# A change to a kernel

A Trainium2 kernel in raw Bass. Each change is traced through the code before it is run; then its result is given, and at the end why.

## The inputs

From the reference program:

~~~python
kernel_name = 'mk_seq_preln_d1_jaxref_r8_61decb'
_drawn_inputs = setup_inputs
def setup_inputs(seed: int=0):
    np.random.seed(seed)
    _w = jnp.asarray
    def _L0_attn_setup():
        import jax, jax.numpy as jnp
        import numpy as np
        import math
        NH, NKV, D = (32, 8, 128)
        def _alibi_slopes(n):
            cp2 = 2 ** math.floor(math.log2(n))
            base = 2.0 ** (-8.0 / cp2)
            slopes = base ** np.arange(1, cp2 + 1, dtype=np.float32)
            if cp2 != n:
                extra_base = 2.0 ** (-4.0 / cp2)
                extra = extra_base ** np.arange(1, 1 + 2 * (n - cp2), 2, dtype=np.float32)
                slopes = np.concatenate([slopes, extra])
            return slopes.astype(np.float32)
        key = jax.random.key(seed)
        k1, k2, k3 = jax.random.split(key, 3)
        B, S, H = (4, 128, 512)
        qkv_out = NH * D + 2 * NKV * D
        return {'hidden_states': jax.random.normal(k1, (B, S, H), jnp.float32) * 0.02, 'w_qkv': jax.random.normal(k2, (H, qkv_out), jnp.float32) * 0.02, 'w_o': jax.random.normal(k3, (NH * D, H), jnp.float32) * 0.02}
    _L0_attn_in = _L0_attn_setup()
    def _L0_ffn_setup():
        import jax, jax.numpy as jnp
        import numpy as np
        IN_F = 512
        OUT_F = 512
        N_CLUSTERS = 64
        THRESHOLD = 0.01
        TEMPERATURE = 0.1
        BATCH, SEQ = (4, 256)
        key = jax.random.key(seed)
        k1, k2, k3, k4, k5 = jax.random.split(key, 5)
        s = 1.0 / np.sqrt(IN_F)
        return {'input': jax.random.normal(k1, (BATCH, SEQ, IN_F), dtype=jnp.float32), 'weight': jax.random.normal(k2, (OUT_F, IN_F), dtype=jnp.float32) * s, 'bias': jax.random.uniform(k3, (OUT_F,), dtype=jnp.float32, minval=-s, maxval=s), 'centroids': jax.random.normal(k4, (N_CLUSTERS, IN_F), dtype=jnp.float32) * s, 'assignments': jax.random.randint(k5, (OUT_F,), 0, N_CLUSTERS, dtype=jnp.int32)}
    _L0_ffn_in = _L0_ffn_setup()
    _d = {'L0_attn_hidden_states': _L0_attn_in['hidden_states'], 'L0_attn_w_qkv': _L0_attn_in['w_qkv'], 'L0_attn_w_o': _L0_attn_in['w_o'], 'L0_ffn_weight': _L0_ffn_in['weight'], 'L0_ffn_bias': _L0_ffn_in['bias'], 'L0_ffn_centroids': _L0_ffn_in['centroids'], 'L0_ffn_assignments': _L0_ffn_in['assignments']}
    _x0 = _d['L0_attn_hidden_states']
    _d['L0_attn_hidden_states'] = jax.random.normal(jax.random.fold_in(jax.random.key(seed), 1), (8, 256, 512), dtype=_x0.dtype)
    del _x0
    return _d
def setup_inputs(seed=0):
    import zlib
    import numpy as np
    out = dict(_drawn_inputs(seed))
    spreads = {}
    factors = {'L0_ffn_bias': 3.354}
    for name, (base, spread) in spreads.items():
        noise = np.random.default_rng([zlib.crc32(name.encode()), seed]).standard_normal(out[name].shape)
        drawn = base * np.exp(spread * noise) if base else spread * noise
        out[name] = jnp.asarray(drawn.astype(out[name].dtype))
    for name, factor in factors.items():
        out[name] = (out[name] * factor).astype(out[name].dtype)
    return out
~~~

## The kernel

This version passes the check below. Parts that the changes do not touch are left out, as marked.

~~~python
from contextlib import ExitStack
import concourse.bass as bass
from concourse import mybir
ALU = mybir.AluOpType
ACT = mybir.ActivationFunctionType
F32 = mybir.dt.float32
F32R = mybir.dt.float32r
BF16 = mybir.dt.bfloat16
I32 = mybir.dt.int32
AX_X = mybir.AxisListType.X
AX_XY = mybir.AxisListType.XY
P = 128
BATCH, SEQ, HID = 8, 256, 512
NH, NKV, D = 32, 8, 128
HPG = NH // NKV
TOK = BATCH * SEQ
TILES = TOK // P
NC = HID // P
UT = 512
QUADS = TOK // UT
TPQ = UT // P
UNITS = NKV * QUADS
QKV_W = (HPG + 2) * D
# ... lines 24 to 27 left out
CLUSTERS = 64
# ... lines 29 to 31 left out
PROJ_OUTS = 6
CHUNKS = 6
PAIRS = 4
# ... lines 35 to 37 left out
BLK = 32
QTILES = 4
def build(nc, x_in, w_qkv, w_o, w_ffn, b_ffn, cents, assign, out):
    ctx = ExitStack()
    with ctx:
        def sem(name):
            return ctx.enter_context(nc.semaphore(name))
        def sb(name, shape, dt, where=ctx):
            return where.enter_context(nc.sbuf_tensor(name, shape, dt))
# ... lines 47 to 65 left out
        raw = sb("raw", [P, 2, QKV_W], F32, att)
        wqkv_hi = sb("wqkv_hi", [P, NC, QKV_W], F32R, att)
        wqkv_lo = sb("wqkv_lo", [P, NC, QKV_W], F32R, att)
        wo_hi = sb("wo_hi", [P, HPG, HID], F32R, att)
        wo_lo = sb("wo_lo", [P, HPG, HID], F32R, att)
        qT_hi = sb("qT_hi", [P, HPG, UT], F32R, att)
        qT_lo = sb("qT_lo", [P, HPG, UT], F32R, att)
# ... lines 73 to 78 left out
        whole = ExitStack()
        ring_whole = sb("ring_whole", [P, RING, 512], F32, whole)
        whole.close()
        ring = sb("ring", [P, RING, 512], F32R, att)
        early = ExitStack()
        early_x = sb("early_x", [P, TPQ, HID], F32, early)
        early.close()
        oT_hi = sb("oT_hi", [P, 3, 512], F32R, att)
        oT_lo = sb("oT_lo", [P, 3, 512], F32R, att)
        bias = sb("bias", [P, HPG, SEQ], F32, att)
        dist = sb("dist", [P, SEQ], F32, att)
# ... lines 90 to 94 left out
        wT_hi, wT_lo = xnT[:, 1, 0], xnT[:, 1, 1]
# ... lines 96 to 100 left out
        w_raw = sb("w_raw", [P, NC, HID], F32, ffn)
        c_raw = sb("c_raw", [P, 2 * NC, CLUSTERS], F32, ffn)
        assigned = sb("assigned", [CLUSTERS, HID], F32, ffn)
        sb("gap", [P, 20 * 256], F32, ffn)
        selected = sb("selected", [P, TILES * HID], F32, ffn)
        cT = sb("cT", [P, NC, 2, CLUSTERS], F32R, ffn)
# ... lines 107 to 114 left out
        ps = ctx.enter_context(nc.psum_tensor("ps", [P, 8, 512], F32))
        PJ = (0, 1)
        TR = (2, 3)
# ... lines 118 to 126 left out
        wc_loaded = sem("wc_loaded")
        bias_loaded = sem("bias_loaded")
        stored = sem("stored")
        pool_step = sem("pool_step")
        pool_marks = sem("pool_marks")
        ident_ready = sem("ident_ready")
        dist_sq = sem("dist_sq")
        raw_split = sem("raw_split")
# ... lines 135 to 140 left out
        qkv_mm = sem("qkv_mm")
# ... lines 142 to 153 left out
        qkv_hi_done = sem("qkv_hi_done")
        pT_hi_done = sem("pT_hi_done")
# ... lines 156 to 162 stand in the diff
        dve_step = sem("dve_step")
        w_last_lo = sem("w_last_lo")
# ... lines 165 to 171 left out
        ln_lo_done = sem("ln_lo_done")
# ... lines 173 to 180 left out
        oT_lo_done = sem("oT_lo_done")
# ... lines 182 to 189 left out
        v_turned = sem("v_turned")
        v_out = sem("v_out")
# ... lines 192 to 198 stand in the diff
        last_step = sem("last_step")
        last_ready = sem("last_ready")
# ... lines 201 to 203 left out
        def first_raw(c):
            at = (QUADS - 1) * TPQ * HID + (c - 2) * QKV_W
            return raw[:, c, :] if c < 2 else acc[:, at:at + QKV_W]
# ... lines 207 to 240 left out
        def out_bank(u, k):
            return (PJ[1], SC[1], PJ[0], SC[0])[k] if isinstance(u, int) and u == UNITS else PJ[k % 2]
        FIRST_SC = (TR[1], SC[0], SC[1], PV[0], PV[1], SC[0])
        def is_first(u):
            return isinstance(u, int) and u == 0
        def is_second(u):
            return isinstance(u, int) and u == 1
# ... lines 248 to 254 stand in the diff
        STORES = ((0, 4), (4, 4), (8, 4), (12, 2), (14, 1))
        def rows(q, j=0, n=TPQ):
            return bass.ds(q * (TPQ * HID) + j * HID, n * HID)
        def ffn_x(p):
            return (x3T_hi, x3T_lo) if p == QUADS - 1 else (x2T_hi, x2T_lo)
        def ln_part(quad, part, j):
            if isinstance(quad, int) and quad == LAST:
                return (x3T_hi, x3T_lo)[part][:, :, j * P:(j + 1) * P]
            if isinstance(quad, int):
                return xnT[:, quad, part, :, j * P:(j + 1) * P]
            flat = xnT[:].rearrange("p q s c t -> p (q s c t)")
            at = quad * (2 * NC * UT) + part * (NC * UT)
# ... lines 267 to 269 left out
        def head_slices(e):
            b, part = e // 3, e % 3
# ... lines 272 to 276 left out
        def chunk_of(c):
            b, part = c // 3, c % 3
# ... lines 279 to 286 left out
        def pv_view(u, k):
# ... lines 288 to 290 left out
            return bank.rearrange("p (i h c) -> p h i c", i=P // BLK, h=HPG)
        def oT_view(u, part, k):
            tile = part[:, k % 3, :]
            if by_tail(u, LAST_CHUNK[k]):
                return tile
            return tile.rearrange("p (h i c) -> p h i c", i=P // BLK, h=HPG)
# ... lines 297 to 299 left out
            return ps[:, LAST_LOGITS, :].rearrange("p (t s c) -> p t s c", t=TPQ, s=2)
        def by_tail(u, c):
            return isinstance(u, int) and u == UNITS and c >= 3
        def ln_tile(L, j):
            if stats_by_act(L):
                return early_x[:, j, :]
            if j < PROB_TILES:
                return prob[:, j, :]
            if isinstance(L, int) and L == 0:
                return vT[:]
            if isinstance(L, int) and L >= 6:
# ... lines 311 to 313 left out
        def _(sp):
            def load_qkv(g, c):
                rows = w_qkv[c * P:(c + 1) * P, :]
                slot, done = first_raw(c), first_loaded[c]
                sp.dma_start(slot[:, 0:HPG * D], rows[:, bass.ds(g * (HPG * D), HPG * D)]).then_inc(done, 16)
                sp.dma_start(slot[:, HPG * D:HPG * D + D], rows[:, bass.ds(g * D + NH * D, D)]).then_inc(done, 16)
                sp.dma_start(slot[:, HPG * D + D:QKV_W], rows[:, bass.ds(g * D + (NH + NKV) * D, D)]).then_inc(done, 16)
            def load_o(g, h):
                rows = w_o[bass.ds(g * (HPG * D) + h * D, D), :]
                sp.dma_start(raw[:, h % 2, 0:HID], rows).then_inc(first_o_loaded[h % 2], 16)
            for t in range(TPQ):
                sp.dma_start(acc[:, t * HID:(t + 1) * HID], x_in[t * P:(t + 1) * P, :]).then_inc(tile_loaded[t], 16)
# ... lines 326 to 332 left out
            for h in range(2):
                sp.wait_ge(raw_split, h + 1)
                load_o(0, h)
            sp.wait_ge(raw_split, NC)
# ... lines 337 to 371 left out
            def last_qkv(g, c):
                sp.wait_ge(raw_split, g * (2 * NC) + c - 1)
                rows = w_qkv[c * P:(c + 1) * P, :]
                kv = rows[:, NH * D:].rearrange("p (a n) -> p a n", a=2)[:, :, bass.ds(g * D, D)]
                sp.dma_start(raw[:, c % 2, 0:HPG * D], rows[:, bass.ds(g * (HPG * D), HPG * D)]).then_inc(last_loaded[c % 2], 16)
                sp.dma_start(raw[:, c % 2, HPG * D:QKV_W].rearrange("p (a n) -> p a n", a=2), kv).then_inc(last_loaded[c % 2], 16)
# ... lines 378 to 408 left out
            for h in range(2, HPG):
                sp.wait_ge(raw_split, NC + h - 1)
# ... lines 411 to 432 left out
            sp.wait_ge(qkv_mm, PROJ_OUTS * (UNITS - QUADS + 1))
            sp.dma_start(w_raw[:], w_ffn.rearrange("(t p) d -> p t d", p=P)).then_inc(wc_loaded, 16)
            sp.dma_start(c_raw[:, 0:NC, :], cents.rearrange("(t p) n -> p t n", p=P)).then_inc(wc_loaded, 16)
            sp.dma_start(assigned[:].bitcast(I32),
                         assign.rearrange("(a n) -> a n", a=1).broadcast_to([CLUSTERS, HID])).then_inc(assign_loaded, 16)
            sp.wait_ge(raw_split, 2 * NC * NKV)
            sp.dma_start(bias_bc[:], b_ffn.rearrange("(a n) -> a n", a=1).broadcast_to([P, HID])).then_inc(bias_loaded, 16)
# ... lines 440 to 442 left out
            last = UNITS - 1
# ... lines 444 to 454 left out
            for t, n in STORES:
                sp.wait_ge(final, t + n)
                sp.dma_start(out[t * P:(t + n) * P, :].rearrange("(t p) d -> p t d", p=P),
                             acc[:, t * HID:(t + n) * HID].rearrange("p (t d) -> p t d", t=n)).then_inc(stored, 16)
            for half in range(2):
                cols = slice(half * (HID // 2), (half + 1) * (HID // 2))
                sp.wait_ge(final, TILES + half)
                sp.dma_start(out[(TILES - 1) * P:, cols], acc[:, (TILES - 1) * HID + cols.start:(TILES - 1) * HID + cols.stop]).then_inc(stored, 16)
            sp.wait_ge(stored, 16 * (len(STORES) + 2))
        @block.gpsimd
        def _(pool):
            pool.sem_inc(pT_lo_done, CHUNKS)
            pool.memset(ident[:], 0.0).then_inc(pool_step, 1)
# ... lines 468 to 470 left out
            pool.iota(dist[:], [[-1, SEQ]], base=P, channel_multiplier=1,
                      allow_small_or_imprecise_dtypes=True).then_inc(pool_step, 1)
            pool.wait_ge(pool_step, 2)
            pool.affine_select(out=ident[:], in_=ident[:], compare_op=ALU.not_equal, fill=1.0, base=0,
                               pattern=[[-1, P]], channel_multiplier=1).then_inc(ident_ready, 1)
# ... lines 476 to 487 stand in the diff
                pool.dma_start(raw[:, c % 2, 0:HPG * D], rows[:, bass.ds(g * (HPG * D), HPG * D)]).then_inc(raw_loaded[c % 2], 16)
                pool.dma_start(raw[:, c % 2, HPG * D:QKV_W].rearrange("p (a n) -> p a n", a=2), kv).then_inc(raw_loaded[c % 2], 16)
            def load_o(g, h):
                pool.dma_start(raw[:, h % 2, 0:HID], w_o[bass.ds(g * (HPG * D) + h * D, D), :]).then_inc(raw_loaded[h % 2], 16)
            def load_after(g, n):
                pool.wait_ge(raw_split, g * (2 * NC) + n + 1)
                if n + 2 < 2 * NC:
                    load_o(g, n + 2 - NC)
                else:
                    load_qkv(g + 1, n + 2 - 2 * NC)
            def split_qkv(g):
                for c in range(NC):
# ... lines 500 to 503 left out
                        pool.wait_ge(raw_loaded[c % 2], g * 64 - 32)
# ... lines 505 to 516 stand in the diff
                                   ALU.subtract).then_inc(pT_lo_done, 1)
            def sum_scores(u, b):
                pool.wait_ge(s_in[b], u * 16 + 16)
                pool.wait_ge(bias_ready, group_count(u))
                by_head = score_tile(b).rearrange("p (i h c) -> p h i c", i=P // BLK, h=HPG)
                pool.tensor_tensor(by_head, by_head, bias[:, :, P:SEQ].rearrange("p h (i c) -> p h i c", c=BLK),
                                   ALU.add).then_inc(scores_summed, 1)
            def pT_lo_first(u):
                pT_lo_part(u, 0)
                sum_scores(u - 1, 1)
                pT_lo_part(u, 1)
                pT_lo_part(u, 2)
            def v_lo_part(u):
                pool.wait_ge(v_hi_done, u + 1)
                pool.tensor_tensor(v_lo[:].rearrange("p t (a e) -> p a t e", a=P // BLK),
                                   vT[:].rearrange("p (a t e) -> p a t e", a=P // BLK, t=TPQ),
                                   v_hi[:].rearrange("p t (a e) -> p a t e", a=P // BLK).bitcast(F32),
                                   ALU.subtract).then_inc(v_lo_done, 1)
            def plain_body(u):
                pT_lo_first(u)
                for c in range(3, CHUNKS):
                    pT_lo_part(u, c)
                v_lo_part(u)
                sum_scores(u, 0)
            def group(g, last):
# ... lines 542 to 544 left out
                pool.sem_inc(pool_marks, 1)
                pool.tensor_scalar(bias[:], bias[:], ALIBI_BASE ** HPG, 1.0, ALU.mult, ALU.mult).then_inc(bias_ready, 1)
                load_after(g, 2)
                load_after(g, 3)
                for c in range(3, CHUNKS):
                    pT_lo_part(u, c)
                v_lo_part(u)
                sum_scores(u, 0)
                pool.wait_ge(wo_mm, g * (4 * QUADS) + 4)
                split_o(g, 0)
# ... lines 555 to 565 stand in the diff
                pT_lo_part(u + 1, 5)
                if not last:
                    load_after(g, 2 * NC - 2)
# ... lines 569 to 574 stand in the diff
                    for c in range(3, CHUNKS):
                        pT_lo_part(u + 3, c)
                    pool.wait_ge(qkv_mm, (g + 1) * (PROJ_OUTS * QUADS))
                    split_qkv(g + 1)
            SETUP = 2 - NC
            pool.wait_ge(ln_ready, TPQ)
            for c in range(NC - 1):
                pool.wait_ge(w_hi_done, c + 1)
                split(first_raw(c), wqkv_hi[:, c, :], wqkv_lo[:, c, :], None)
            pool.wait_ge(raw_split, NC - 1)
            pool.wait_ge(w_last_lo, 1)
            pool.sem_inc(raw_split, 1)
# ... lines 587 to 596 left out
            pool.wait_ge(dist_sq, 3 + HPG)
            pool.sem_inc(bias_ready, 1)
# ... lines 599 to 604 left out
            pool.wait_ge(raw_split, 2 * NC)
            pool.sem_inc(wo_ready, 1)
# ... lines 607 to 617 left out
            pool.wait_ge(qkv_mm, PROJ_OUTS * QUADS)
            split_qkv(1)
            with pool.Fori(1, NKV - 1) as g:
                group(g, False)
            group(NKV - 1, True)
            def with_bias(p, j):
                at = rows(p, j, 1)
                if p < 2:
                    pool.wait_ge(hits_done, p + 1)
                    pool.tensor_scalar(selected[:, at], bias_bc[:], selects(p)[:, j:j + 1], 1.0, ALU.mult,
                                       ALU.mult).then_inc(bias_scaled, 1)
# ... lines 629 to 633 left out
            plain_body(UNITS - 1)
            with_bias(1, 0)
            with_bias(1, 1)
# ... lines 637 to 644 stand in the diff
                    with_bias(p, j)
        @block.scalar
        def _(act):
            act.sem_inc(pT_hi_done, CHUNKS)
            act.sem_inc(oT_hi_done, QTILES)
            act.sem_inc(cl_exp_done, 1)
# ... lines 651 to 653 left out
            def ln_sums(L):
                act.wait_ge(x_loaded[L], 16)
                for j in range(TPQ):
                    ins = act.activation(ring_whole[:, j, :], acc[:, rows(L, j, 1)], ACT.Copy, accum_out=sums[:, j:j + 1])
                ins.then_inc(sums_done, 1)
            def ln_squares(L):
                act.wait_ge(sums_done, 1)
                act.activation(negmean[:], sums[:], ACT.Copy, scale=-1.0 / HID).then_inc(means_done, 1)
                act.wait_ge(means_done, 1)
                for j in range(TPQ):
                    ins = act.activation(ring_whole[:, j, :], acc[:, rows(L, j, 1)], ACT.Square, bias=negmean[:, j:j + 1],
                                         accum_out=squares[:, j:j + 1])
# ... lines 666 to 671 stand in the diff
                act.wait_ge(qkv_mm, u * PROJ_OUTS + i + 1)
                src = ps[:, proj_bank(u, i), :]
                if i == 0:
                    ins = act.activation(kT[:, :, 0, :], src.rearrange("p (t k) -> p t k", t=TPQ), ACT.Copy)
                else:
                    ins = act.activation(qT_hi[:, i - 1, :], src, ACT.Copy, scale=SCALE)
                ins.then_inc(qkv_hi_done, 1)
            def pT_hi_part(u, c):
                act.wait_ge(pv_mm, u * CHUNKS + c - 1)
                if by_tail(u, c):
                    act.wait_ge(tail_pT_mm, c - 2)
                    source = ps[:, TR[c % 2], :]
                else:
                    act.wait_ge(p_in[c], u * 16)
                    source = whole_slot(c)
                act.activation(pT_hi[:, c % 2, :], source, ACT.Copy).then_inc(pT_hi_done, 1)
            def oT_hi_part(u, k):
                act.wait_ge(pv_mm, u * CHUNKS + LAST_CHUNK[k] + 1)
                act.activation(oT_view(u, oT_hi, k), pv_view(u, k), ACT.Copy).then_inc(oT_hi_done, 1)
# ... lines 691 to 696 left out
            def normalise(u, pair):
                act.wait_ge(rinv_done, u * PAIRS + pair + 1)
                b = pair // 2
                last = isinstance(u, int) and u == UNITS - 1 and pair == PAIRS - 1
# ... lines 701 to 707 left out
            def v_hi_part(u):
                act.wait_ge(v_in, u * 16 + (16 + 16 * (P // BLK) if isinstance(u, int) and u == UNITS - 1 else 16))
                act.wait_ge(pv_mm, u * CHUNKS + CHUNKS)
                act.activation(v_hi[:].rearrange("p t (a e) -> p a t e", a=P // BLK),
                               vT[:].rearrange("p (a t e) -> p a t e", a=P // BLK, t=TPQ), ACT.Copy).then_inc(v_hi_done, 1)
            def copy_logits(p):
                act.wait_ge(logitT_mm, p + 1)
                act.activation(logitT[:], ps[:, logit_bank(p), :], ACT.Copy).then_inc(logitT_copied, 1)
# ... lines 716 to 722 left out
            def copy_low():
                act.wait_ge(logit_mm, QUADS)
                act.activation(logitT[:, 0:TPQ * CLUSTERS].rearrange("p (t c) -> p t c", t=TPQ), last_logits()[:, :, 1, :],
                               ACT.Copy).then_inc(low_copied, 1)
# ... lines 727 to 817 left out
            def first_w_hi(c):
                act.wait_ge(first_loaded[c], 48)
                act.activation(wqkv_hi[:, c, :], first_raw(c), ACT.Copy).then_inc(w_hi_done, 1)
# ... lines 821 to 831 left out
            body(0, True, False, 1, 1)
            second_unit(1)
# ... lines 834 to 845 stand in the diff
            exps(u - 1, 3)
            exps(u - 1, 4)
# ... lines 848 to 858 stand in the diff
            oT_hi_part(u, 2)
            ln_root(6)
            oT_hi_part(u, 3)
# ... lines 862 to 873 left out
        def _(dve):
# ... lines 875 to 879 left out
            dve.sem_inc(oT_lo_done, QTILES)
            dve.sem_inc(added, QTILES)
# ... lines 882 to 885 left out
            def ln_var(L):
                if stats_by_act(L):
                    dve.wait_ge(squares_done, 1)
                    dve.tensor_scalar(rs[:, 0, :], squares[:], 1.0 / HID, LN_EPS, ALU.mult, ALU.add).then_inc(var_ready, 1)
                    return
                dve.wait_ge(ln_step, ln_base(L) + 1)
                dve.sem_inc(dve_marks, 1)
# ... lines 893 to 909 left out
            def ln_apply(L, j, quad, u=None):
                if isinstance(u, int) and u == UNITS:
                    dve.wait_ge(tail_pT_mm, 3 if j == 0 else 2)
                elif u is not None and j == 0:
                    dve.wait_ge(p_turned, u * CHUNKS - 3)
                elif u is not None and j < PROB_TILES:
                    dve.wait_ge(p_turned, u * CHUNKS - 1)
                if not (isinstance(L, int) and L == 0):
                    dve.wait_ge(ln_mm, L * TPQ - TPQ + j + 1)
                    if j >= PROB_TILES and not stats_by_act(L) and not (isinstance(L, int) and L >= 6):
                        dve.wait_ge(ln_mm, L * TPQ + 1)
                if stats_by_act(L):
                    dve.tensor_scalar(ln_tile(L, j), acc[:, rows(quad, j, 1)], negmean[:, j:j + 1], rs[:, 5, j:j + 1],
                                      ALU.add, ALU.mult).then_inc(ln_ready, 1)
                else:
                    dve.tensor_scalar(ln_tile(L, j), acc[:, rows(quad, j, 1)], meanvar[:, j, 0:1], rs[:, 5, j:j + 1],
# ... lines 926 to 931 stand in the diff
                dve.wait_ge(qkv_hi_done, u * (PROJ_OUTS - 1) + i + 1)
                src = ps[:, proj_bank(u, i), :]
                if i == 0:
                    ins = dve.tensor_tensor(kT[:, :, 1, :], src.rearrange("p (t k) -> p t k", t=TPQ),
                                            kT[:, :, 0, :].bitcast(F32), ALU.subtract)
                else:
                    ins = dve.scalar_tensor_tensor(qT_lo[:, i - 1, :], src, SCALE, qT_hi[:, i - 1, :].bitcast(F32),
                                                   ALU.mult, ALU.subtract)
                ins.then_inc(qk_lo_done, 1)
            def turn_v(u):
                dve.wait_ge(qkv_mm, u * PROJ_OUTS + PROJ_OUTS)
                dve.wait_ge(v_lo_done, u)
                dve.wait_ge(p_turned, u * CHUNKS)
                dve.transpose(vT[:].rearrange("p (b t e) -> p t b e", b=P // BLK, t=TPQ),
                              ps[:, proj_bank(u, PROJ_OUTS - 1), :].rearrange("p (t b c) -> p t b c", t=TPQ, b=P // BLK)).then_inc(v_turned, 1)
            def turn_scores(u, b):
# ... lines 948 to 953 left out
                dve.transpose(score_tile(b).rearrange("p (j h c) -> p h j c", h=HPG, c=BLK),
                              ps[:, score_bank(u, 3 * b), :].rearrange("p (h r j) -> p h j r", h=HPG, j=P // BLK)).then_inc(keys_turned, 1)
            def turn(v, c):
# ... lines 957 to 964 left out
                if qt == 0:
                    source = score_tile(b).rearrange("p (j h c) -> p h j c", j=P // BLK, h=HPG)
                else:
                    source = prob[:, 1:3, :].rearrange("p t (e k) -> p (t e) k", e=2)[:, :, kt * P:(kt + 1) * P]
                    source = source.rearrange("p h (j c) -> p h j c", c=BLK)
                dve.transpose(whole_slot(c).rearrange("p (j h c) -> p h j c", h=HPG, c=BLK), source).then_inc(p_turned, 1)
            def tail_pT_lo_part(c):
                dve.wait_ge(pT_hi_done, UNITS * CHUNKS + c + 1)
                dve.wait_ge(pv_mm, UNITS * CHUNKS + (1 if c == CHUNKS - 1 else c - CHUNKS + 1))
                dve.tensor_tensor(ring_slot(c), ps[:, TR[c % 2], :], pT_hi[:, c % 2, :].bitcast(F32),
                                  ALU.subtract).then_inc(tail_pT_lo, 1)
            def oT_lo_part(u, k):
                dve.wait_ge(oT_hi_done, u * QTILES + k + 1)
                dve.tensor_tensor(oT_view(u, oT_lo, k), pv_view(u, k), oT_view(u, oT_hi, k).bitcast(F32),
                                  ALU.subtract).then_inc(oT_lo_done, 1)
# ... lines 980 to 983 left out
            def add_bias(u, e):
                b, part = e // 3, e % 3
# ... lines 986 to 991 left out
                dve.wait_ge(s_mm, u * BIASED + 3 * b + part + 2)
                dve.sem_inc(dve_marks, 1)
# ... lines 994 to 1003 left out
            def invert_sums(u, pair):
                dve.wait_ge(exp_done, u * BIASED + (2, 3, 5, 6)[pair])
                at = slice(pair * HPG, (pair + 1) * HPG)
# ... lines 1007 to 1009 left out
            def cluster_bias(p):
# ... lines 1011 to 1014 left out
                dve.tensor_scalar(cl_bias[:], cl_nmax[:], INV_TEMP, None, ALU.mult).then_inc(cl_max_done, 1)
            def cluster_hits(p):
# ... lines 1017 to 1019 left out
                for j in range(TPQ):
# ... lines 1021 to 1026 stand in the diff
                                  cl_exp[:].rearrange("p (t c) -> p c t", c=CLUSTERS), AX_X, ALU.max).then_inc(ffn_step, 1)
                ffn_wait(p, 4)
                dve.sem_inc(hits_done, 1)
            def last_max():
# ... lines 1031 to 1037 left out
                dve.tensor_scalar(cl_bias[:], cl_nmax[:], INV_TEMP, None, ALU.mult).then_inc(cl_max_done, 1)
            def last_cluster_hits():
                dve.wait_ge(cl_exp_done, QUADS + 1)
                dve.tensor_scalar(cl_rinv[:], cl_sum[:], THRESHOLD, None, ALU.mult).then_inc(last_step, 1)
# ... lines 1042 to 1049 left out
                dve.sem_inc(hits_done, 1)
            def dense_part(p, quad, j):
# ... lines 1052 to 1054 left out
                dve.scalar_tensor_tensor(selected[:, at], ps[:, dense_bank(p, j), :], selects(p)[:, j:j + 1], selected[:, at],
                                         ALU.mult, ALU.add).then_inc(dense_out, 1)
            def body(u, proj, attn, L=None, quad=None, source=None, p=None, lag=2):
                for i in range(PROJ_OUTS + lag - 2):
# ... lines 1059 to 1074 left out
                    if proj and i == PROJ_OUTS - 1:
# ... lines 1076 to 1078 left out
                    if attn:
# ... lines 1080 to 1085 left out
                        if i - lag in (1, 2):
                            oT_lo_part(u, i - lag - 1)
                    if L is not None and attn:
                        if i == 1:
                            ln_scale(L)
                            ln_apply(L, 0, source, u)
# ... lines 1092 to 1101 stand in the diff
                            ln_stats_of(L, source, 1)
                        elif i == 1:
                            ln_stats_of(L, source, 2)
                            ln_stats_of(L, source, 3)
                            ln_var(L)
                        elif i == 2:
                            ln_scale(L)
                            ln_apply(L, 0, source)
                        elif i == 3:
                            ln_apply(L, 1, source)
                            ln_apply(L, 2, source)
                        else:
                            if i == 4:
                                ln_apply(L, 3, source)
                            for j in ln_tiles_at(u, i):
                                ln_lo(L, j, quad)
                if is_first(u):
# ... lines 1119 to 1136 left out
                    ln_lo(2, 0, 2)
                    ln_lo(2, 1, 2)
                    turn(u, 2)
# ... lines 1140 to 1149 stand in the diff
                    add_bias(u, 0)
                    add_bias(u, 1)
                    invert_sums(u, 0)
                add_out(u, 1)
                if p is not None:
                    cluster_bias(p)
                    if p == 1:
# ... lines 1157 to 1162 stand in the diff
                    add_bias(u, 1)
                if p == 0:
                    dense_part(p, source, 1)
                if p is not None:
# ... lines 1167 to 1172 left out
                if p == 0:
                    dense_part(p, source, 2)
# ... lines 1175 to 1217 left out
            dve.sem_inc(dense_out, TPQ)
# ... lines 1219 to 1225 left out
            for j in range(TPQ):
                ln_lo(0, j, 0)
            dve.wait_ge(w_hi_done, NC)
            dve.tensor_tensor(wqkv_lo[:, NC - 1, :], first_raw(NC - 1), wqkv_hi[:, NC - 1, :].bitcast(F32),
                              ALU.subtract).then_inc(w_last_lo, 1)
            dve.wait_ge(dist_sqrt, 1)
            step(dve.reciprocal(bias[:, 1, :], bias[:, 0, :]))
            step(dve.tensor_tensor(bias[:, 2, :], bias[:, 1, :], dist[:], ALU.mult))
            step(dve.tensor_tensor(bias[:, 3, :], bias[:, 2, :], bias[:, 0, :], ALU.add))
            dve.tensor_scalar(dist[:], bias[:, 3, :], -0.5, None, ALU.mult).then_inc(dist_ready, 1)
            dve.wait_ge(x_loaded[1], 16)
            body(0, True, False, 1, 1, 1)
            dve.wait_ge(x_loaded[3], 16)
            second_unit(1)
# ... lines 1240 to 1250 stand in the diff
            dve.tensor_scalar(onehot[:], assigned[:], cluster_id[:], None, ALU.is_equal).then_inc(onehot_ready, 1)
            dve.wait_ge(bias_loaded, 16)
            body(UNITS - 2, True, True, 4, 0, 0, 0)
            body(UNITS - 1, True, True, 5, 0, 1, 1)
            u = UNITS
            def finish(t, n):
                at = slice(t * HID, (t + n) * HID)
                mask = ps[:, MASK_BANK, :].bitcast(I32).rearrange("p (a n) -> p a n", a=1).broadcast_to([P, n, HID])
# ... lines 1259 to 1263 left out
            find_max(u - 1, 1)
            dve.wait_ge(added, u * QTILES)
# ... lines 1266 to 1275 stand in the diff
            tail_pT_lo_part(4)
            ln_var(6)
            tail_pT_lo_part(5)
            oT_lo_part(u, 2)
# ... lines 1280 to 1287 left out
            oT_lo_part(u, 3)
            add_and_count(1)
            for j in range(TPQ):
                ln_lo(6, j, 0)
# ... lines 1292 to 1297 left out
            cluster_bias(2)
            for j in range(TPQ):
# ... lines 1300 to 1305 stand in the diff
            dve.wait_ge(sel_mm, 2)
            finish(0, 4)
# ... lines 1308 to 1320 left out
            for half in range(2):
                cols = slice(half * (HID // 2), (half + 1) * (HID // 2))
# ... lines 1323 to 1325 left out
                dve.scalar_tensor_tensor(selected[:, at], ps[:, (PV[1], TR[0])[half], cols], selects(3)[:, 3:4], selected[:, at],
                                         ALU.mult, ALU.add).then_inc(dense_out, 1)
# ... lines 1328 to 1330 left out
        def _(pe):
# ... lines 1332 to 1339 left out
            pe.sem_inc(pv_mm, CHUNKS)
            pe.sem_inc(wo_mm, QTILES)
# ... lines 1342 to 1346 left out
            def ln_transpose(L, j):
                pe.wait_ge(ln_ready, L * TPQ + j + 1)
                if stats_by_act(L):
                    if j == 0:
                        pe.wait_ge(scores_biased, 2)
                    elif j >= 2:
                        pe.wait_ge(ln_lo_done, L * TPQ + j - 1)
                elif not own_banks(L) and j == TPQ - 1:
                    pe.wait_ge(ln_lo_done, L * TPQ + 1)
                for c in range(NC):
                    ins = pe.transpose(ps[:, ln_bank(L, j), c * P:(c + 1) * P], ln_tile(L, j)[:, c * P:(c + 1) * P], ident[:])
                ins.then_inc(ln_mm, 1)
            def project_first():
                pe.wait_ge(ln_hi_done, TPQ)
                x_hi, x_lo = [lambda c, part=part: xnT[:, 0, part, c, :] for part in range(2)]
                cols = (HPG * D, 0)
# ... lines 1363 to 1373 left out
                for i in range(2):
                    for c in range(NC):
                        if i == 0:
# ... lines 1377 to 1393 stand in the diff
                for h in range(HPG):
                    col = (h % 2) * SEQ + kt * P
                    source = prob[:, 1 + h // 2, col:col + P] if qt else prob[:, 0, h * P:(h + 1) * P]
                    ins = pe.transpose(ps[:, TR[c % 2], h * P:(h + 1) * P], source, ident[:])
# ... lines 1398 to 1469 left out
            def dense(p, j, chunks=range(NC)):
                at = slice(j * P, (j + 1) * P)
                n = p * TPQ + j
                if 0 in chunks and n < FFN_TAIL:
                    pe.wait_ge(dense_out, n + 3)
                elif 0 in chunks and p == QUADS - 1 and j < 2:
                    pe.wait_ge(dense_out, n + 1)
                x_hi, x_lo = ffn_x(p)
                for c in chunks:
                    term = ((x_hi[:, c, at], x_lo[:, c, at]), (wT_hi[:, c, :], wT_lo[:, c, :]))
                    ins = three_pass(ps[:, dense_bank(p, j), :], [term], c == 0, c == NC - 1)
                if NC - 1 in chunks:
                    ins.then_inc(dense_mm, 1)
            def body(u, proj, attn, L=None, p=None, lag=2):
                for i in range(PROJ_OUTS + lag - 2):
                    if proj and i < PROJ_OUTS:
                        if i < 2:
                            if attn:
                                pe.wait_ge(added, u * QTILES + i - 1)
                        elif i > 2:
                            pe.wait_ge(qk_lo_done, 4 if is_first(u) and i == PROJ_OUTS - 1 else u * 5 + i - 2)
                        if not is_first(u) or i > 1:
                            project(u, i)
                        elif i == 0:
                            project_first()
                    if attn:
# ... lines 1496 to 1508 stand in the diff
                if attn:
# ... lines 1510 to 1516 left out
                if proj:
                    pe.wait_ge(qk_lo_done, u * 5 + 5)
                    if L is not None and attn:
                        pe.wait_ge(ln_lo_done, L * TPQ + 2)
                    scores_by_key(u, 0)
                if attn:
# ... lines 1523 to 1552 left out
                if attn:
                    pe.wait_ge(added, u * QTILES + 2)
                    project_out(u, 3)
                if p == 0:
                    dense(p, 3)
# ... lines 1558 to 1560 left out
            def second_unit(u):
                project(u, 0)
                ln_transpose(2, 0)
                ln_transpose(2, 1)
                project(u, 1)
                pe.wait_ge(keys_turned, 1)
                project(u, 2)
# ... lines 1568 to 1574 stand in the diff
                pe.wait_ge(keys_turned, 2)
# ... lines 1576 to 1584 stand in the diff
                pe.wait_ge(qk_lo_done, u * 5 + 5)
                project_out(u, 1)
# ... lines 1587 to 1652 left out
            dense(2, 0, (0, 1))
            transpose_logits(2)
            dense(2, 0, (2, 3))
            pe.wait_ge(added, u * QTILES + QTILES)
            for j in range(TPQ):
                ln_transpose(7, j)
            logits_by_token(3)
            dense(2, 1)
            dense(2, 2, (0, 1))
# ... lines 1662 to 1664 left out
                pe.matmul(any_hits, quad_hits[:, p * CLUSTERS:(p + 1) * CLUSTERS], ones[:], start=p == 0, stop=False)
            pe.wait_ge(last_ready, 1)
# ... lines 1667 to 1676 stand in the diff
            dense(3, 1)
            dense(3, 2)
# ... lines 1679 to 1682 left out
def kernel(**inputs):
# ... lines 1684 to 1688 left out
    for name in _INS:
        a = np.ascontiguousarray(inputs[name])
        if name == 'L0_attn_hidden_states':
            a = a.reshape(TOK, HID)
        elif name in ('L0_ffn_weight', 'L0_ffn_centroids'):
# ... lines 1694 to 1700 left out
~~~

## The check

Each version is built for the chip and then run in the instruction-level simulator with its race detector on. The run must end, and the outputs must be finite and agree with the reference within bounds. A version can fail by a data race, a semaphore race, a deadlock, NaN or inf, wrong values, a read of memory that it has not written, or a refusal by the build. The simulator fills memory that was never written with NaN and refuses most reads of bytes that still belong to an earlier tile. The race detector takes semaphore waits and drains, with what follows from them, as order. Queue order serves between TensorE's matmuls and transposes, except in the row-tile case below; on another engine it does not order a compute instruction's write after an earlier compute instruction's read, whatever the distance. It also counts as data races, when nothing orders them, two engines on one PSUM bank and 32-partition quadrant, reads included; two matmuls from different row tiles of one tiling mode into one bank and quadrant; and two Pool instructions in which different Q7 cores both read or both write the same 16 partitions, the cores being counted from each operand's start partition. A wait on an engine's compute instruction covers its earlier compute instructions. Most reads of SBUF or PSUM bytes last written under another tensor's name are refused, padding included.

## Change 1, to the kernel above

~~~diff
--- before.py
+++ after.py
@@ -156,7 +156,6 @@
         oT_hi_done = sem("oT_hi_done")
         exp_done = sem("exp_done")
         v_hi_done = sem("v_hi_done")
-        wT_hi_done = sem("wT_hi_done")
         logitT_copied = sem("logitT_copied")
         cl_exp_done = sem("cl_exp_done")
         low_copied = sem("low_copied")
@@ -192,7 +191,7 @@
         v_in = sem("v_in")
         v_lo_done = sem("v_lo_done")
         added = sem("added")
-        wT_lo_done = sem("wT_lo_done")
+        wT_done = sem("wT_done")
         cl_max_done = sem("cl_max_done")
         hits_done = sem("hits_done")
         dense_out = sem("dense_out")
@@ -248,7 +247,7 @@
         def ln_tiles_at(u, i):
             if u < 2:
                 return {4: (0, 1), 5: (2, 3)}.get(i, ())
-            return {3: (0,), 4: (1, 2), 5: (3,)}.get(i, ())
+            return {4: (0, 1, 2), 5: (3,)}.get(i, ())
         def score_bank(u, i):
             return FIRST_SC[i] if is_first(u) else SC[i % 2]
         MASK_BANK = PJ[1]
@@ -476,12 +475,29 @@
             pool.tensor_scalar(dist[:], dist[:], 1.0, None, ALU.max).then_inc(dist_sq, 1)
             pool.wait_ge(ident_ready, 1)
             pool.tensor_tensor(fold[:], ident[:, 0:CLUSTERS], ident[:, CLUSTERS:P], ALU.add).then_inc(ffn_consts, 1)
+            def split_hi(source, hi):
+                pool.sem_inc(pool_marks, 1)
+                pool.tensor_scalar(hi, source, 1.0, 1.0, ALU.mult, ALU.mult).then_inc(pool_step, 1)
+            def split_lo(source, hi, lo, count):
+                if count is not None:
+                    pool.wait_ge(pool_step, count)
+                else:
+                    pool.sem_inc(pool_marks, 1)
+                pool.tensor_tensor(lo, source, hi.bitcast(F32), ALU.subtract).then_inc(raw_split, 1)
             def split(source, hi, lo, count):
-                pool.sem_inc(pool_marks, 1)
                 if count is not None:
-                    pool.tensor_scalar(hi, source, 1.0, 1.0, ALU.mult, ALU.mult).then_inc(pool_step, 1)
-                    pool.wait_ge(pool_step, count)
-                pool.tensor_tensor(lo, source, hi.bitcast(F32), ALU.subtract).then_inc(raw_split, 1)
+                    split_hi(source, hi)
+                split_lo(source, hi, lo, count)
+            def split_dense(c):
+                pool.wait_ge(wc_loaded, 32)
+                pool.wait_ge(qkv_mm, PROJ_OUTS * (UNITS - 2))
+                if c < NC:
+                    source, hi, lo = w_raw[:, c, :], wT_hi[:, c, :], wT_lo[:, c, :]
+                else:
+                    source, hi, lo = c_raw[:, 0:NC, :], cT[:, :, 0, :], cT[:, :, 1, :]
+                split_hi(source, hi)
+                pool.wait_ge(pool_step, 2 * NC * NKV + SETUP + c + 1)
+                pool.tensor_tensor(lo, source, hi.bitcast(F32), ALU.subtract).then_inc(wT_done, 1)
             def load_qkv(g, c):
                 rows = w_qkv[c * P:(c + 1) * P, :]
                 kv = rows[:, NH * D:].rearrange("p (a n) -> p a n", a=2)[:, :, bass.ds(g * D, D)]
@@ -505,12 +521,17 @@
                     else:
                         pool.wait_ge(last_loaded[c % 2], g * 32)
                     split(raw[:, c % 2, :], wqkv_hi[:, c, :], wqkv_lo[:, c, :], g * (2 * NC) + SETUP + c + 1)
-            def split_o(g, h):
-                if isinstance(g, int) and g == 0:
+            def split_o(g, h, part=None):
+                if part == 1:
+                    pass
+                elif isinstance(g, int) and g == 0:
                     pool.wait_ge(first_o_loaded[h % 2], 16 * (h // 2 + 1))
                 else:
                     pool.wait_ge(raw_loaded[h % 2], g * 64 - 32 + 16 * (h // 2 + 1))
-                split(raw[:, h % 2, 0:HID], wo_hi[:, h, :], wo_lo[:, h, :], g * (2 * NC) + SETUP + NC + h + 1)
+                if part != 1:
+                    split_hi(raw[:, h % 2, 0:HID], wo_hi[:, h, :])
+                if part != 0:
+                    split_lo(raw[:, h % 2, 0:HID], wo_hi[:, h, :], wo_lo[:, h, :], g * (2 * NC) + SETUP + NC + h + 1)
             def pT_lo_part(u, c):
                 pool.wait_ge(pT_hi_done, u * CHUNKS + c + 1)
                 pool.tensor_tensor(ring_slot(c), whole_slot(c), pT_hi[:, c % 2, :].bitcast(F32),
@@ -555,11 +576,14 @@
                 load_after(g, NC)
                 pT_lo_part(u + 1, 0)
                 sum_scores(u, 1)
-                for h in range(1, HPG):
-                    pT_lo_part(u + 1, h)
-                    split_o(g, h)
-                    if h == 1:
-                        load_after(g, NC + 1)
+                pT_lo_part(u + 1, 1)
+                split_o(g, 1)
+                load_after(g, NC + 1)
+                pT_lo_part(u + 1, 2)
+                split_o(g, 2)
+                split_o(g, 3, 0)
+                pT_lo_part(u + 1, 3)
+                split_o(g, 3, 1)
                 pool.wait_ge(raw_split, g * (2 * NC) + 2 * NC)
                 pool.sem_inc(wo_ready, 1)
                 pT_lo_part(u + 1, 4)
@@ -569,6 +593,9 @@
                     load_after(g, 2 * NC - 1)
                 v_lo_part(u + 1)
                 sum_scores(u + 1, 0)
+                if last:
+                    for c in range(NC + 1):
+                        split_dense(c)
                 plain_body(u + 2)
                 if not last:
                     pT_lo_first(u + 3)
@@ -637,8 +664,8 @@
             pT_lo_part(UNITS, 0)
             pT_lo_part(UNITS, 1)
             sum_scores(UNITS - 1, 1)
+            pT_lo_part(UNITS, 2)
             with_bias(1, 2)
-            pT_lo_part(UNITS, 2)
             with_bias(1, 3)
             for p in range(2, QUADS):
                 for j in range(TPQ):
@@ -666,6 +693,8 @@
                 ins.then_inc(squares_done, 1)
             def ln_hi(L, j, quad):
                 act.wait_ge(ln_mm, L * TPQ + j + 1)
+                if isinstance(L, int) and L == QUADS and j == 0:
+                    act.wait_ge(wT_done, NC + 1)
                 act.activation(ln_part(quad, 0, j), ps[:, ln_bank(L, j), :].rearrange("p (c t) -> p c t", c=NC),
                                ACT.Copy).then_inc(ln_hi_done, 1)
             def proj_hi(u, i):
@@ -834,12 +863,6 @@
             body(2, True, True, 3, 3)
             with act.Fori(QUADS - 1, UNITS - 2) as u:
                 body(u, True, True)
-            act.wait_ge(wc_loaded, 32)
-            act.wait_ge(qkv_mm, PROJ_OUTS * (UNITS - 2))
-            for c in range(NC):
-                act.activation(wT_hi[:, c, :], w_raw[:, c, :], ACT.Copy).then_inc(wT_hi_done, 1)
-            act.wait_ge(raw_split, 2 * NC * NKV)
-            act.activation(cT[:, :, 0, :], c_raw[:, 0:NC, :], ACT.Copy).then_inc(wT_hi_done, 1)
             body(UNITS - 2, True, True, 4, 0, 0)
             body(UNITS - 1, True, True, 5, 0, 1)
             u = UNITS
@@ -848,11 +871,11 @@
             pT_hi_part(u, 0)
             pT_hi_part(u, 1)
             normalise(u - 1, 2)
+            pT_hi_part(u, 2)
             exps(u - 1, 5)
-            pT_hi_part(u, 2)
+            pT_hi_part(u, 3)
+            oT_hi_part(u, 0)
             normalise(u - 1, 3)
-            oT_hi_part(u, 0)
-            pT_hi_part(u, 3)
             oT_hi_part(u, 1)
             pT_hi_part(u, 4)
             pT_hi_part(u, 5)
@@ -926,6 +949,8 @@
                                       ALU.subtract, ALU.mult).then_inc(ln_ready, 1)
             def ln_lo(L, j, quad):
                 dve.wait_ge(ln_hi_done, L * TPQ + j + 1)
+                if isinstance(L, int) and L == QUADS and j == 0:
+                    dve.wait_ge(wT_done, NC + 1)
                 dve.tensor_tensor(ln_part(quad, 1, j), ps[:, ln_bank(L, j), :].rearrange("p (c t) -> p c t", c=NC),
                                   ln_part(quad, 0, j).bitcast(F32), ALU.subtract).then_inc(ln_lo_done, 1)
             def proj_lo(u, i):
@@ -1021,6 +1046,7 @@
                     e = cl_exp[:, j * CLUSTERS:(j + 1) * CLUSTERS]
                     ins = dve.tensor_scalar(e, e, cl_rinv[:, j:j + 1], THRESHOLD, ALU.mult, ALU.is_gt)
                 ins.then_inc(ffn_step, 1)
+            def cluster_any(p):
                 ffn_wait(p, 3)
                 dve.tensor_reduce(selects(p), cl_exp[:].rearrange("p (t c) -> p t c", t=TPQ), AX_X, ALU.max)
                 dve.tensor_reduce(quad_hits[:, bass.ds(p * CLUSTERS, CLUSTERS)],
@@ -1092,10 +1118,12 @@
                         elif i == 2:
                             ln_apply(L, 1, source, u)
                             ln_apply(L, 2, source, u)
-                        elif i == 3:
+                        elif i == 4:
                             ln_apply(L, 3, source, u)
-                        for j in ln_tiles_at(u, i - 1):
-                            ln_lo(L, j, quad)
+                            ln_lo(L, 0, quad)
+                        elif i == 5:
+                            ln_lo(L, 1, quad)
+                            ln_lo(L, 2, quad)
                     elif L is not None:
                         if i == 0:
                             ln_stats_of(L, source, 0)
@@ -1140,10 +1168,10 @@
                     ln_apply(2, 3, 2)
                     proj_lo(u + 1, 2)
                     return
+                if L is not None:
+                    ln_lo(L, 3, quad)
                 add_out(u, 0)
                 turn_scores(u, 0)
-                if L is not None:
-                    ln_lo(L, 3, quad)
                 oT_lo_part(u, 2)
                 oT_lo_part(u, 3)
                 if p is None:
@@ -1157,6 +1185,7 @@
                         add_bias(u, 0)
                         add_bias(u, 1)
                     cluster_hits(p)
+                    cluster_any(p)
                 if p == 0:
                     dense_part(p, source, 0)
                     add_bias(u, 0)
@@ -1240,11 +1269,6 @@
             body(2, True, True, 3, 3, 3)
             with dve.Fori(QUADS - 1, UNITS - 2) as u:
                 body(u, True, True)
-            for c in range(NC):
-                dve.wait_ge(wT_hi_done, c + 1)
-                dve.tensor_tensor(wT_lo[:, c, :], w_raw[:, c, :], wT_hi[:, c, :].bitcast(F32), ALU.subtract).then_inc(wT_lo_done, 1)
-            dve.wait_ge(wT_hi_done, NC + 1)
-            dve.tensor_tensor(cT[:, :, 1, :], c_raw[:, 0:NC, :], cT[:, :, 0, :].bitcast(F32), ALU.subtract).then_inc(wT_lo_done, 1)
             dve.wait_ge(ffn_consts, 3)
             dve.wait_ge(assign_loaded, 16)
             step(dve.tensor_copy(assigned[:], assigned[:].bitcast(I32)))
@@ -1266,10 +1290,10 @@
             ln_stats_of(6, 2, 0)
             invert_sums(u - 1, 3)
             ln_stats_of(6, 2, 1)
+            tail_pT_lo_part(3)
+            oT_lo_part(u, 0)
             dense_part(1, 1, 2)
             ln_stats_of(6, 2, 2)
-            oT_lo_part(u, 0)
-            tail_pT_lo_part(3)
             ln_stats_of(6, 2, 3)
             oT_lo_part(u, 1)
             dense_part(1, 1, 3)
@@ -1300,6 +1324,7 @@
                 ln_lo(7, j, LAST)
             cluster_hits(2)
             last_max()
+            cluster_any(2)
             last_cluster_hits()
             dve.wait_ge(sel_mm, 1)
             dve.tensor_scalar(cluster_sel[:], ps[0:CLUSTERS, PV[0], 0:P], 0.0, None, ALU.is_gt).then_inc(csel_ready, 1)
@@ -1377,17 +1402,18 @@
                             pe.wait_ge(*((raw_split, c + 1) if c < NC - 1 else (w_last_lo, 1)))
                         ins = one(i, c, wqkv_lo, x_hi, stop=c == NC - 1)
                     ins.then_inc(qkv_mm, 1)
-            def project(u, i):
+            def project(u, i, chunks=range(NC)):
                 col = HPG * D if i == 0 else (HPG + 1) * D if i == PROJ_OUTS - 1 else (i - 1) * D
                 flat = xnT[:].rearrange("p q s c t -> p (q s c t)")
                 at = [quad_of(u) * (2 * NC * UT) + n * UT for n in range(2 * NC)]
                 terms = [((wqkv_hi[:, c, col:col + D], wqkv_lo[:, c, col:col + D]),
                           (flat[:, bass.ds(at[c], UT)], flat[:, bass.ds(at[NC + c], UT)])) for c in range(NC)]
-                for c in range(NC):
+                for c in chunks:
                     if i == 0:
                         pe.wait_ge(raw_split, (u >> 2) * (2 * NC) + c + 1)
                     ins = three_pass(ps[:, proj_bank(u, i), :], terms[c:c + 1], c == 0, c == NC - 1)
-                ins.then_inc(qkv_mm, 1)
+                if NC - 1 in chunks:
+                    ins.then_inc(qkv_mm, 1)
             def transpose_probs(u, c):
                 b, qt, kt = chunk_of(c)
                 pe.wait_ge(probs_ready, u * PAIRS - PAIRS + pair_of(c) + 1)
@@ -1496,13 +1522,13 @@
                         if i == 1:
                             pe.wait_ge(v_lo_done, u)
                         if i == 1 and p is not None:
-                            pe.wait_ge(wT_lo_done, NC + 1)
+                            pe.wait_ge(wT_done, NC + 1)
                             pe.wait_ge(cl_exp_done, p + 1)
                             pe.wait_ge(dense_out, p * TPQ + TPQ)
                         if lag <= i < CHUNKS - 2 + lag:
                             apply_v(u, i - lag)
                     if L is not None:
-                        if attn and i == 3:
+                        if attn and i == 4:
                             pe.wait_ge(scores_biased, u * BIASED - 1)
                         for j in ln_tiles_at(u, i):
                             ln_transpose(L, j)
@@ -1568,7 +1594,6 @@
                 pe.wait_ge(qk_lo_done, u * 5 + 1)
                 project(u, 3)
                 ln_transpose(2, 2)
-                ln_transpose(2, 3)
                 pe.wait_ge(qk_lo_done, u * 5 + 2)
                 project(u, 4)
                 pe.wait_ge(v_lo_done, u)
@@ -1576,9 +1601,11 @@
                 pe.wait_ge(scores_biased, 4)
                 apply_v(u, 0)
                 pe.wait_ge(qk_lo_done, u * 5 + 3)
-                project(u, 5)
+                project(u, 5, (0, 1, 2))
                 apply_v(u, 1)
+                project(u, 5, (3,))
                 apply_v(u, 2)
+                ln_transpose(2, 3)
                 pe.wait_ge(qk_lo_done, u * 5 + 4)
                 pe.wait_ge(wo_ready, 1)
                 project_out(u, 0)
@@ -1667,10 +1694,11 @@
             for j in range(TPQ):
                 ins = pe.matmul(any_hits, last_hits[:, j * CLUSTERS:(j + 1) * CLUSTERS], ones[:], start=False, stop=j == TPQ - 1)
             ins.then_inc(sel_mm, 1)
+            dense(2, 2, (2,))
             pe.wait_ge(csel_ready, 1)
             pe.wait_ge(onehot_ready, 1)
             pe.matmul(ps[:, MASK_BANK, :], cluster_sel[:], onehot[:], start=True, stop=True).then_inc(sel_mm, 1)
-            dense(2, 2, (2, 3))
+            dense(2, 2, (3,))
             pe.wait_ge(cl_exp_done, QUADS)
             dense(2, 3)
             dense(3, 0)
~~~

### Trace

1. Hunks in order.
   - Semaphores `wT_hi_done` and `wT_lo_done` go; `wT_done` comes.
   - `ln_tiles_at` for u>=2 becomes `{4: (0, 1, 2), 5: (3,)}`.
   - Pool: `split` is cut into `split_hi`/`split_lo`; `split_dense` is new (w_raw, c_raw into wT, cT).
   - `split_o` gains `part`; the `group` loop is unrolled, with the hi half of head 3 earlier.
   - Pool: five `split_dense` calls in the last group; `pT_lo_part(UNITS, 2)` goes before `with_bias(1, 2)`.
   - ACT: `ln_hi` waits `wT_done`; the weight copies go; the tail is reordered.
   - DVE: `ln_lo` waits `wT_done`; `cluster_any` is cut off `cluster_hits`; `ln_apply(L, 3)` moves to i==4; `ln_lo(L, 3)` moves before `add_out`; the weight subtractions go; the tail is reordered; `last_max()` precedes `cluster_any(2)`.
   - PE: `project` takes chunks; new wait name; tile 0 moves to i==4; `ln_transpose(2, 3)` moves later; dense(2,2) is cut into (2,) and (3,).

2. Pool counts. `split_o(7, 3)` waits pool_step 56-2+4+3+1 = 62. `split_dense(c)` waits 64-2+c+1: 63 for c=0, 65 for c=2, 67 for c=4. Each `split_hi` adds one, and with `last` true no `split_qkv(8)` comes between. In `split_o(g, 3, 0)` then `split_o(g, 3, 1)`, the instruction between is `pT_lo_part`, which increments `pT_lo_done`. The count stays exact.

3. Head 3 early: could raw[:,1] be unloaded or wo_hi[:,3] still be read? `load_after(g, NC + 1)` has n=5 and issues load_o(g,3) before it; the hi half still waits raw_loaded at g*64-32+32. `pool.wait_ge(wo_mm, g * (4 * QUADS) + 4)` precedes all `split_o` of the group, so the previous group's reads are finished. The lo half still waits its hi. Closed by those waits.

4. `split_dense` source and destination. wc_loaded 32 is both DMAs, 16 each. wT is xnT quad 1, and qkv_mm 6*30 = 180 covers units 0..29, the same bound ACT used. The removed block also carried `raw_split` 64 before cT; Pool itself waits raw_split g*8+8 = 64 in group 7 before `sem_inc(wo_ready, 1)`, which precedes `split_dense`. All operands are SBUF and F32 or F32R in the form `split` already uses, so GpSimd's lack of PSUM access (the Trainium skill, PSUM) is not touched. All start at partition 0, so each Q7 core keeps its own partitions.

5. Can `split_dense` block Pool for ever? It stands after `sum_scores(u + 1, 0)`, u+1 = 29, which needs unit 29's scores, which PE issues after its projections. So qkv_mm 180 is met. SP issues both wc DMAs at qkv_mm 174, before its raw_split 64 wait. PE body 30 waits wT_done 5 at i==1 before its first `apply_v`; Pool produces the five before `plain_body(30)` and needs nothing from body 30. No cycle.

6. The removed waits on DVE: is the `assigned` write still ordered against old att bytes? DVE formerly inherited raw_split 64 and qkv_mm 180 through wT_hi_done. In body 29 `turn_v(29)` waits qkv_mm 29*6+6 = 180. `add_out(29, ·)` depends on project_out for unit 28, in group 7, and Pool signals that group's `wo_ready` after raw_split 64; the exact wait line for this group is left out. Both facts plausibly remain. `assigned` has its own assign_loaded wait.

7. Layer norm in bodies 2, 30, 31. `ln_apply(L, 3)` waits ln_mm L*4+1, tile 0's transpose, now at PE i=4; DVE issues the apply at i=4, so both moved by one trip. PE i=4 needs qk_lo_done u*5+2 and `apply_v(u, 2)`, one trip on from the old i=3 requirements. Tile 3 at PE i=5 waits ln_lo_done L*4+1, which DVE issues at i=4 after apply 3. For L=4: ln_mm 17, ln_lo_done 17. scores_by_key waits L*4+2 = 18, supplied at DVE i=5. `ln_lo(L, 3)` before `add_out` needs ln_mm L*4+4, which PE gives before project_out's later work. ACT's loop lines are left out.

8. Does the new wT_done wait in `ln_hi`/`ln_lo` (L==4, j==0) block? Pool's supply was shown independent of body 30, and PE had already passed that wait at i==1. Harmless; the only awaited value is the final 5.

9. Second unit. PE does project(1,5) chunks 0..2, `apply_v(1, 1)`, chunk 3, `apply_v(1, 2)`, then tile 3. qkv_mm increments only with chunk 3, so unit 1 still adds six; start and stop stay on c 0 and 3. `turn(u, 2)` is issued in DVE's first-body tail and proj_lo(1,2) follows, so apply_v 2 has its DVE input. The places of ACT's `ln_hi(2, 3)` and DVE's `ln_lo(2, 3)` are left out; a place before pT_hi(1,2) on ACT would deadlock, and nothing printed shows it.

10. Tail, u=32. `pT_hi_part(32, 2)` waits pv_mm 193, chunk 0; it needs no exps 5. `pT_hi_part(32, 3)` waits pv_mm 194 and tail_pT_mm 1. Chunk 3 belongs to the second half, and ACT has normalised pair 2 already; normalise 3 waits for DVE's `invert_sums(u - 1, 3)`, which follows exps 5. DVE then takes tail_pT_lo(3) (pT_hi_done 196, pv_mm 190) before oT_lo(0), in ACT's order. Pool's pT_lo 2 matches too. PE's tail order is left out, so a project_out(32,0) ahead of the chunk 3 transpose cannot be excluded.

11. `cluster_any(2)` after `last_max()`: could ACT's last exp overwrite cl_exp while DVE still reduces it? `last_max` increments cl_max_done, and `cluster_any(2)` then reads `cl_exp[:]`. If the last exp wrote cl_exp behind that increment alone, this would race. The destination is in left-out lines; `last_hits`, `last_step` and `last_logits` show a path with its own buffers. For p 0 and 1 the two calls are adjacent, as before.

12. dense(2,2) in chunks (0,1), (2,), (3,): already interrupted by the any_hits and mask matmuls, still started at 0 and finished at 3; dense_mm counts once.

13. Weighing: no certain fault appears in the printed lines. The riskiest new access is Pool's write of wT over quad 1, closed by qkv_mm 180 and wT_done 5; the cl_exp overlap is the strongest open doubt, then a deadlock in hidden ACT or PE order. The forecast is a pass with reservation.

Verdict before the run: it passes the check (chance of passing: 66 in 100).

### Result

The version failed with a data race.

~~~text
RaceCondition: Single-core race (core 0)
READ(early_x) without proper synchronization with prior op WRITE(oT_lo) which is DVE instruction #98, but this READ is only synchronized with DVE instructions through #93.
Prior Instruction I-2249 : DVE TensorTensor wait:S[oT_hi_done]>=5 out=[dt.float32r@oT_lo_set:[[1536, 128], [1, 512]]] in=[dt.float32@ps_set+2048:[[4096, 128], [32, 4], [128, 4], [1, 32]], dt.float32@oT_hi_set:[[1536, 128], [1, 512]]] op=AluOpType.subtract  update:S[oT_lo_done]++1
Current Instruction I-3483 :  PE Matmult wait:S[ln_lo_done]>=10 out=[dt.float32@ps_set+1024:[[4096, 128], [1, 128]]] in=[dt.float32@ident_set:[[128, 128], [1, 128]], dt.float32@early_x_set+1536:[[2048, 128], [1, 128]]] start_tensor_calc=True stop_tensor_calc=True is_transpose=True tile_size=(128, 128) tile_position=(0, 0) 
~~~

## Trying a fix

PE's `ln_transpose(2, 3)` reads `early_x` from +1536, tile 3. `early` is closed before `oT_hi` is allocated, so the bytes are shared: `oT_hi` takes 3 × 512 elements, and `oT_lo[:, 0, :]` starts at 1536. The DVE writer waits `oT_hi_done` 5 = 1*4 + 0 + 1, so it is `oT_lo_part(1, 0)`, behind `oT_hi_part(1, 0)` and, through `pv_mm`, `apply_v(1, 0)`. Before the change the transpose preceded that `apply_v`; the change put it after `apply_v(u, 2)`, so tile 3 is overwritten first. The PE's `ln_lo_done` 10 orders only older DVE work. The repair lets the existing `pv_mm` chain cover the read: the transpose goes directly before `apply_v(u, 0)`, still later than originally. A wait at the late place would not restore the data. Tiles 0 to 2 are already transposed earlier.

~~~diff
--- before.py
+++ after.py
@@ -1600,4 +1600,5 @@
                 pe.wait_ge(keys_turned, 2)
                 pe.wait_ge(scores_biased, 4)
+                ln_transpose(2, 3)
                 apply_v(u, 0)
                 pe.wait_ge(qk_lo_done, u * 5 + 3)
@@ -1606,5 +1607,4 @@
                 project(u, 5, (3,))
                 apply_v(u, 2)
-                ln_transpose(2, 3)
                 pe.wait_ge(qk_lo_done, u * 5 + 4)
                 pe.wait_ge(wo_ready, 1)
~~~

`oT_lo_part(1, 0)` then follows the tile 3 read through `pv_mm` and `oT_hi_done`. The transpose's own waits, `ln_ready` 12 and `ln_lo_done` 10, are met by `ln_apply(2, 3)` and `ln_lo(2, 1)`, which DVE issues in its first body; a new deadlock is unlikely. All counts stay the same. What remains is a later fault that this one hid: the weights written by Pool, the `cluster_any(2)` read of `cl_exp`, or the order in the tail. Hence a pass with moderate confidence. Chance of passing: 70 in 100.

The patched version passed the check.

The run confirms that tile 3's transpose directly before `apply_v(u, 0)` closes the race with all else in the change left in place; the patched version was not run on a chip. The patch cures the fault through waits already there. It gives up part of the change: the transpose no longer follows `apply_v(u, 2)` and the split `project(u, 5)`. The body of `apply_v` with its `pv_mm` increment, and `LAST_CHUNK`, are in left-out lines; the patch rests on them, and the clean run bears the chain out. No other printed place needs mending.

## Why change 1 failed

The rule is one of lifetime: `early.close()` frees `early_x` before `oT_hi` and `oT_lo` are allocated, so a slot of `early_x` may be read only until the first write of the slot laid over it. Before the change that held by PE's queue order together with the waits behind it: the transpose stood ahead of `apply_v(u, 0)`, whose `pv_mm` increment `oT_hi_part` awaits before DVE may write.

A chip could be harmed: the architecture page of the Trainium skill calls unsynchronised access by independent engines a real hazard, and PE could transpose the low part of the attention output in place of normalised input (not run).

The trace in hindsight. Step 9 visited the move and missed it. It checked the `qkv_mm` counts, the start and stop flags and the input of `apply_v`, then looked only for a deadlock around tile 3. It took for granted that the bytes of `ln_tile(2, 3)` live as long as the transpose needs them, though the allocations and `return early_x[:, j, :]` are printed. Step 13 repeated the miss: it found no certain fault in the printed lines and ranked other doubts first.

The doubt of step 11 about `cl_exp` and the deadlock doubt of step 10 sit in lines that the patched version keeps, so they were not faults under this check. The deadlock doubt of step 9 concerned the late place, which the patch gives up; but the failing run had reached that transpose, behind `apply_v(1, 2)` on the queue, so that deadlock was not there either. The counts recomputed in steps 2, 3 and 10 hold.

To carry over. When an instruction that reads an overlaid buffer is moved later on its queue, work out which slot of the later tensor shares its bytes. Then check whether an instruction it moved past is the one whose semaphore releases that slot's writer.
